# A change to a kernel

A Trainium2 kernel in raw Bass. Each change is traced through the code before it is run; then its result is given, and at the end why.

## The inputs

The reference program's inputs, by name, type and shape:

~~~text
x: float32 [128, 512]
src: int32 [2048]
dst: int32 [2048]
edge_type_8: int32 [2048]
edge_weight: float32 [2048]
edge_weight1: float32 [2048, 1]
L0_gnn_Wk: float32 [512, 256]
L0_gnn_Wq: float32 [512, 256]
L0_gnn_Wv: float32 [512, 512]
L0_gnn_Ek: float32 [2, 256]
L0_gnn_Eq: float32 [2, 256]
L0_gnn_Ev: float32 [2, 512]
L0_gnn_idx_bias: float32 [1]
L0_gnn_idx_mult: float32 [1]
L1_gnn_basis0: float32 [4, 512, 512]
L1_gnn_comp0: float32 [8, 4]
L1_gnn_bias0: float32 [512]
L1_gnn_loop0: float32 [512, 512]
L1_gnn_basis1: float32 [4, 512, 512]
L1_gnn_comp1: float32 [8, 4]
L1_gnn_bias1: float32 [512]
L1_gnn_loop1: float32 [512, 512]
L2_gnn_U: float32 [512, 64]
L2_gnn_s: float32 [64]
L2_gnn_Vt: float32 [64, 512]
L2_gnn_bias: float32 [512]
L3_gnn_W: float32 [512, 512]
L3_gnn_b: float32 [512]
~~~

## The kernel

This version passes the check below.

~~~python
from contextlib import ExitStack
import concourse.bass as bass
from concourse import mybir
ALU = mybir.AluOpType
ACT = mybir.ActivationFunctionType
AX_X = mybir.AxisListType.X
F32 = mybir.dt.float32
F32R = mybir.dt.float32r
I32 = mybir.dt.int32
BF16 = mybir.dt.bfloat16
P = 128
D = 512
DC = D // P
EC = 16
RELS = 8
BASES = 4
HID = 256
RANK = 64
LN_EPS = 1e-5
SCALE = float(D) ** -0.5
RING = 4
BATCH = 4
NB = EC // BATCH
TILES = 2 * (BASES + 1)
RAW = 5
SLOTS = 5
HALF = D // 2
WARM = 30
LO_ON_VECTOR = (3, 4)
NORM, W1, EK, EQ, IDXB, IDXM, COMP0, COMP1, S2, SMALLS = 0, 16, 32, 36, 40, 41, 42, 74, 106, 107
def gnn_stack(nc: bass.Bass, x_d, ints_d, smalls_d, biases_d, ev_d, wkq_d, wv_d, conv_d, u_d, vt_d, w3_d, out_d):
    with ExitStack() as ctx:
        def sb(name, shape, dt=F32):
            return ctx.enter_context(nc.sbuf_tensor(name, shape, dt))
        def psum(name):
            return ctx.enter_context(nc.psum_tensor(name, [P, D], F32))
        def sem(name):
            return ctx.enter_context(nc.semaphore(name))
        ps_t = [psum("ps_t0"), psum("ps_t1")]
        ps_sc = psum("ps_sc")
        ps_x = psum("ps_x")
        ps_a = psum("ps_a")
        ps_b = psum("ps_b")
        ps_c = psum("ps_c")
        ps_o = psum("ps_o")
        m_banks = (ps_o, ps_c)
        turned_banks = ((ps_x, ps_o), (ps_x, ps_t[1]))
        agg_banks = (ps_o, ps_t[0])
        z_banks = (ps_x, ps_t[1])
        l2_banks = (ps_b, ps_t[0])
        l3_banks = (ps_c, ps_o)
        raw = [sb(f"raw{i}", [P, DC, D]) for i in range(RAW)]
        slot = [sb(f"slot{i}", [P, 2, DC, D], F32R) for i in range(SLOTS)]
        u_w = sb("u_w", [P, DC, RANK])
        vt_w = sb("vt_w", [RANK, D])
        bias_b = sb("bias_b", [P, 3, D])
        bias2 = sb("bias2", [1, D])
        ev = sb("ev", [2, D])
        wkq, wv, w3 = raw[0], raw[1], raw[(2 + TILES) % RAW]
        ints = sb("ints", [P, 3, EC], I32)
        smalls = sb("smalls", [P, SMALLS])
        iota = sb("iota", [P, RELS * P])
        ident = sb("ident", [P, P])
        zeros = sb("zeros", [P, HALF], BF16)
        ones = sb("ones", [1, P])
        eq_b = sb("eq_b", [P, 2, 2, P])
        ends = sb("ends", [P, 3, EC])
        norm_hl = sb("norm_hl", [P, 2, EC], F32R)
        gate = sb("gate", [P, 4, EC])
        gate_hl = sb("gate_hl", [P, 2, EC], F32R)
        hb_flat = sb("hb_flat", [P, 2 * BASES * D], F32R)
        src_oh = hb_flat[:, 0:EC * P].rearrange("p (c n) -> p c n", c=EC)
        src_n01 = hb_flat[:, EC * P:2 * EC * P].rearrange("p (k j b n) -> p k j b n", k=2, j=2, b=BATCH)
        src_n2 = sb("src_n2", [P, 2, BATCH, P], F32R)
        src_n = [src_n01[:, 0, :, :, :], src_n01[:, 1, :, :, :], src_n2[:]]
        hb_hl = hb_flat[:].rearrange("p (j b n) -> p j b n", j=2, b=BASES)
        dst_oh = slot[3][:].rearrange("p a c n -> p a (c n)").rearrange("p a (c n) -> p a c n", c=EC)
        dst_lo = slot[2][:, 0, :, :].rearrange("p c n -> p (c n)").rearrange("p (c n) -> p c n", c=EC)
        key_oh = slot[4][:].rearrange("p a c n -> p (a c n)").rearrange("p (r n) -> p r n", r=RING)
        cnt_s = sb("cnt_s", [P, 2, P])
        gate_c = sb("gate_c", [P, P])
        t_sb = sb("t_sb", [P, RELS, P])
        adj = sb("adj", [P, BASES, P])
        adj_hl = [sb(f"adj_hl{l}", [P, 2, BASES, P], F32R) for l in range(2)]
        adj_sum = sb("adj_sum", [P, P])
        adj_t = sb("adj_t", [P, P])
        cnt_i = sb("cnt_i", [P, P])
        norm_adj = sb("norm_adj", [P, P])
        deg = sb("deg", [P, 3])
        x0 = sb("x0", [P, D])
        stats = sb("stats", [P, 8])
        std = sb("std", [P, 4])
        rstd = sb("rstd", [P, 4])
        tot = sb("tot", [P, 4, 2])
        neg_mean = sb("neg_mean", [P, 4])
        ssq = sb("ssq", [P, 4, 2])
        cen = sb("cen", [P, D])
        h_t = sb("h_t", [P, DC, P])
        h_hl = sb("h_hl", [P, 2, DC, P], F32R)
        kq = sb("kq", [P, D])
        kq_t = sb("kq_t", [P, 4, P])
        v_sb = sb("v_sb", [P, D])
        bias_s = sb("bias_s", [P, 2, P])
        att = sb("att", [P, 2, P])
        row_max = sb("row_max", [P, 2])
        prob = sb("prob", [P, P])
        prob_s = sb("prob_s", [P, 2, P])
        row_sum = sb("row_sum", [P, 2])
        gate_mass = sb("gate_mass", [P, 2])
        prob_t = sb("prob_t", [P, P])
        mass_t = sb("mass_t", [2, P])
        x1 = sb("x1", [P, D])
        x1_bias = sb("x1_bias", [P, D])
        x2 = sb("x2", [P, D])
        low = sb("low", [RANK, P])
        scaled, norm_row, norm_t = att, bias_s[:, 0, :], bias_s[:, 1, :]
        h0, h1, squares, loop_sb, x3, x4, z_t = x1, kq, v_sb, v_sb, kq, v_sb, h_t
        names = """ld_ints ld_smalls ld_x ld_bias_b ld_bias2 ld_ev ld_wkq ld_wv ld_u ld_vt ld_w3
            iota_ready ident_ready ones_ready var0 std0 h0_ready h0_turned h_t0 ends_ready norm_hl_ready gate_z gate_e gate_steps
            gate_hl_ready src_rows dst_rows gate_hi_rows gate_lo_rows warm_ready sc_used sc_taken src_n_rows key_rows t_used t_taken
            kq_done kq_taken v_done v_taken kq_turned kq_t_ready
            eq_ready qk_done att_max prob_ready mass_ready p_turned p_t_ready m_done x_ready x1_bias_ready
            mean_ready ssq_ready var_ready std_ready rstd_ready cen_ready turned h_hi h_lo hb_hi hb_lo
            loop_taken adj_mix adj_hi adj_lo agg_done h1_ready conv_done
            adj_sum_ready adj_turned adj_t_ready deg_ready deg_std norm_row_ready norm_t_ready
            norm_turned2 norm_ready scaled_ready z_done z_taken low_done low_taken l2_done
            l3_done x4_ready stored w_used chain_v chain_a chain_g""".split()
        S = {n: sem(n) for n in names}
        ld_tile = [sem(f"ld_tile{k}") for k in range(TILES)]
        hi_ready = sem("hi_ready")
        lo_by_vector = sem("lo_by_vector")
        lo_by_pool = sem("lo_by_pool")
        def lo_wait(eng, k):
            mine = [j for j in range(k + 1) if (j in LO_ON_VECTOR) == (k in LO_ON_VECTOR)]
            eng.wait_ge(lo_by_vector if k in LO_ON_VECTOR else lo_by_pool, len(mine))
        def raw_of(k):
            return raw[(2 + k) % RAW]
        block = ctx.enter_context(nc.Block())
        @block.sync
        def _(sp):
            sp.dma_start(ints[:], ints_d).then_inc(S["ld_ints"], 16)
            sp.dma_start(smalls[:], smalls_d).then_inc(S["ld_smalls"], 16)
            sp.dma_start(x0[:], x_d).then_inc(S["ld_x"], 16)
            sp.dma_start(wkq[:], wkq_d.rearrange("(c p) n -> p c n", p=P)).then_inc(S["ld_wkq"], 16)
            sp.dma_start(wv[:], wv_d.rearrange("(c p) n -> p c n", p=P)).then_inc(S["ld_wv"], 16)
            sp.dma_start(ev[:], ev_d).then_inc(S["ld_ev"], 16)
            for k in range(TILES):
                if k == RAW - 2:
                    sp.wait_ge(S["kq_done"], 1)
                if k == RAW - 1:
                    sp.wait_ge(S["v_done"], 1)
                if k >= RAW:
                    sp.wait_ge(hi_ready, 2 * (k - RAW + 1))
                    lo_wait(sp, k - RAW)
                sp.dma_start(raw_of(k)[:], conv_d[k].rearrange("(c p) n -> p c n", p=P)).then_inc(ld_tile[k], 16)
                if k == 2:
                    for j in range(3):
                        sp.dma_start(bias_b[:, j, :], biases_d[j:j + 1, :].broadcast_to([P, D])).then_inc(S["ld_bias_b"], 16)
                    sp.dma_start(bias2[:], biases_d[3:4, :]).then_inc(S["ld_bias2"], 16)
                    sp.dma_start(u_w[:], u_d.rearrange("(c p) n -> p c n", p=P)).then_inc(S["ld_u"], 16)
                    sp.dma_start(vt_w[:], vt_d).then_inc(S["ld_vt"], 16)
            sp.wait_ge(hi_ready, 2 * (TILES - RAW + 1))
            lo_wait(sp, TILES - RAW)
            sp.dma_start(w3[:], w3_d.rearrange("(c p) n -> p c n", p=P)).then_inc(S["ld_w3"], 16)
            for i in range(2):
                sp.wait_ge(S["x4_ready"], i + 1)
                sp.dma_start(out_d[:, i * HALF:(i + 1) * HALF], x4[:, i * HALF:(i + 1) * HALF]).then_inc(S["stored"], 16)
            sp.wait_ge(S["stored"], 32)
        def slot_free(eng, k):
            if k in (2, 3):
                eng.wait_ge(S["sc_used"], EC)
            if k == 4:
                eng.wait_ge(S["t_used"], EC)
            if k >= SLOTS:
                eng.wait_ge(S["w_used"], k - SLOTS + 1)
        def low_part(eng, k, done):
            eng.wait_ge(hi_ready, 2 * (k + 1))
            slot_free(eng, k)
            eng.tensor_tensor(slot[k % SLOTS][:, 1, :, :].rearrange("p c n -> p (c n)"), raw_of(k)[:].rearrange("p c n -> p (c n)"),
                              slot[k % SLOTS][:, 0, :, :].rearrange("p c n -> p (c n)").bitcast(F32), ALU.subtract).then_inc(done, 1)
        @block.gpsimd
        def _(pool):
            pool.iota(iota[:], pattern=[[1, RELS * P]], base=0, channel_multiplier=0,
                      allow_small_or_imprecise_dtypes=True).then_inc(S["iota_ready"], 1)
            pool.memset(ident[:], 0.0).then_inc(S["chain_g"], 1)
            pool.wait_ge(S["chain_g"], 1)
            pool.affine_select(out=ident[:], in_=ident[:], compare_op=ALU.not_equal, fill=1.0, base=0,
                               pattern=[[-1, P]], channel_multiplier=1).then_inc(S["ident_ready"], 1)
            pool.memset(ones[:], 1.0).then_inc(S["ones_ready"], 1)
            for b in range(NB):
                if b == 0:
                    pool.wait_ge(S["norm_hl_ready"], 2)
                pool.wait_ge(S["src_rows"], b + 1)
                if b >= 3:
                    pool.wait_ge(S["t_used"], BATCH * (b - 2))
                for j in range(2):
                    w = norm_hl[:, j, b * BATCH:(b + 1) * BATCH].bitcast(F32).rearrange("p (b o) -> p b o", o=1)
                    pool.tensor_tensor(src_n[b % 3][:, j, :, :], src_oh[:, b * BATCH:(b + 1) * BATCH, :].bitcast(F32),
                                       w.broadcast_to([P, BATCH, P]), ALU.mult).then_inc(S["src_n_rows"], 1)
            for k in range(TILES):
                if k not in LO_ON_VECTOR:
                    low_part(pool, k, lo_by_pool)
                if k == 2:
                    pool.wait_ge(S["x_ready"], 2)
                    pool.wait_ge(S["ld_bias_b"], 48)
                    pool.tensor_tensor(x1_bias[:], x1[:], bias_b[:, 1, :], ALU.add).then_inc(S["x1_bias_ready"], 1)
        @block.scalar
        def _(act):
            act.wait_ge(S["gate_z"], 1)
            act.activation(gate[:, 1, :], gate[:, 0, :], ACT.Exp, scale=-1.0).then_inc(S["gate_e"], 1)
            act.wait_ge(S["var0"], 2)
            act.activation(std[:, 0:1], stats[:, 7:8], ACT.Sqrt).then_inc(S["std0"], 1)
            def gate_lo(c):
                b = c // BATCH
                act.wait_ge(S["dst_rows"], b + 1)
                if c == 0:
                    act.wait_ge(S["gate_hl_ready"], 2)
                act.activation(dst_lo[:, c, :], dst_oh[:, 0, c, :].bitcast(F32), ACT.Copy,
                               scale=gate_hl[:, 1, c:c + 1].bitcast(F32)).then_inc(S["gate_lo_rows"], 1)
            for c in range(4):
                gate_lo(c)
            act.wait_ge(S["h0_turned"], 1)
            act.activation(h_t[:].rearrange("p c n -> p (c n)"), ps_x[:], ACT.Relu).then_inc(S["h_t0"], 1)
            for c in range(4, EC):
                gate_lo(c)
            act.wait_ge(S["kq_done"], 1)
            act.copy(kq[:], ps_a[:]).then_inc(S["kq_taken"], 1)
            def high_part(k):
                act.wait_ge(ld_tile[k], 16)
                slot_free(act, k)
                for i in range(2):
                    act.copy(slot[k % SLOTS][:, 0, 2 * i:2 * i + 2, :].rearrange("p c n -> p (c n)"),
                             raw_of(k)[:, 2 * i:2 * i + 2, :].rearrange("p c n -> p (c n)")).then_inc(hi_ready, 1)
            act.wait_ge(S["kq_turned"], 1)
            act.copy(kq_t[:].rearrange("p c n -> p (c n)"), ps_x[:]).then_inc(S["kq_t_ready"], 1)
            high_part(0)
            act.wait_ge(S["att_max"], 1)
            act.activation(prob[:], att[:, 1, :], ACT.Exp, bias=row_max[:, 1:2], scale=SCALE,
                           accum_out=row_sum[:, 0:1]).then_inc(S["prob_ready"], 1)
            act.wait_ge(S["v_done"], 1)
            act.copy(v_sb[:], ps_b[:]).then_inc(S["v_taken"], 1)
            act.wait_ge(S["p_turned"], 1)
            act.copy(prob_t[:], ps_x[:, 0:P]).then_inc(S["p_t_ready"], 1)
            act.copy(mass_t[:], ps_x[0:2, P:2 * P]).then_inc(S["p_t_ready"], 1)
            high_part(1)
            def deviation(n, x):
                act.wait_ge(S["mean_ready"], n)
                act.activation(squares[:], x[:], ACT.Square, bias=neg_mean[:, n:n + 1],
                               accum_out=ssq[:, n, 0:1]).then_inc(S["ssq_ready"], 1)
            def root(n):
                act.wait_ge(S["var_ready"], n)
                act.activation(std[:, n:n + 1], ssq[:, n, 1:2], ACT.Sqrt).then_inc(S["std_ready"], 1)
            def turned_high(n):
                for i in range(2):
                    act.wait_ge(S["turned"], 2 * (n - 1) + i + 1)
                    act.activation(h_hl[:, 0, 2 * i:2 * i + 2, :].rearrange("p c n -> p (c n)"), turned_banks[n - 1][i][:, 0:HALF],
                                   ACT.Relu).then_inc(S["h_hi"], 1)
            def basis_high(l, b):
                act.wait_ge(S["w_used"], (BASES + 1) * l + b + 1)
                if l == 1 and b == 0:
                    act.wait_ge(S["agg_done"], 2)
                ps = (ps_a, ps_b)[b % 2]
                if l == 0:
                    act.activation(hb_hl[:, 0, b, :], ps[:], ACT.Copy, scale=rstd[:, 1:2]).then_inc(S["hb_hi"], 1)
                else:
                    act.copy(hb_hl[:, 0, b, :], ps[:]).then_inc(S["hb_hi"], 1)
            act.wait_ge(S["m_done"], 2)
            deviation(1, x1)
            turned_high(1)
            root(1)
            act.wait_ge(S["t_used"], EC)
            for i in range(2):
                act.copy(t_sb[:, 4 * i:4 * i + 4, :].rearrange("p r n -> p (r n)"), ps_t[i][:]).then_inc(S["t_taken"], 1)
            high_part(2)
            high_part(3)
            act.wait_ge(S["rstd_ready"], 1)
            basis_high(0, 0)
            high_part(4)
            basis_high(0, 1)
            high_part(5)
            basis_high(0, 2)
            act.wait_ge(S["adj_mix"], BASES * RELS)
            act.copy(adj_hl[0][:, 0, :, :].rearrange("p b n -> p (b n)"), adj[:].rearrange("p b n -> p (b n)")).then_inc(S["adj_hi"], 1)
            basis_high(0, 3)
            high_part(6)
            act.wait_ge(S["deg_ready"], 1)
            act.activation(deg[:, 1:2], deg[:, 0:1], ACT.Sqrt).then_inc(S["deg_std"], 1)
            turned_high(2)
            high_part(7)
            basis_high(1, 0)
            high_part(8)
            basis_high(1, 1)
            high_part(9)
            basis_high(1, 2)
            act.wait_ge(S["adj_mix"], 2 * BASES * RELS)
            act.copy(adj_hl[1][:, 0, :, :].rearrange("p b n -> p (b n)"), adj[:].rearrange("p b n -> p (b n)")).then_inc(S["adj_hi"], 1)
            basis_high(1, 3)
            def take_z(n):
                for i in range(2):
                    act.wait_ge(S["z_done"], 2 * (n - 1) + i + 1)
                    act.copy(z_t[:, 2 * i:2 * i + 2, :].rearrange("p c n -> p (c n)"), z_banks[i][:, 0:HALF]).then_inc(S["z_taken"], 1)
            deviation(2, x2)
            root(2)
            take_z(1)
            act.wait_ge(S["low_done"], 1)
            act.activation(low[:], ps_a[0:RANK, 0:P], ACT.Copy, scale=smalls[0:RANK, S2:S2 + 1]).then_inc(S["low_taken"], 1)
            deviation(3, x3)
            root(3)
            take_z(2)
        @block.vector
        def _(dve):
            chain = [0]
            def link(ins):
                chain[0] += 1
                ins.then_inc(S["chain_v"], 1)
                dve.wait_ge(S["chain_v"], chain[0])
            def spread(a):
                return a.rearrange("p (b o) -> p b o", o=1).broadcast_to([P, BATCH, P])
            def batch_rows(b, part):
                cs = slice(b * BATCH, (b + 1) * BATCH)
                columns = iota[:, 0:P].rearrange("p (o n) -> p o n", o=1).broadcast_to([P, BATCH, P])
                if part == 0:
                    dve.tensor_tensor(src_oh[:, cs, :], columns, spread(ends[:, 0, cs]), ALU.is_equal).then_inc(S["src_rows"], 1)
                if part == 1:
                    dve.tensor_tensor(dst_oh[:, 0, cs, :], columns, spread(ends[:, 1, cs]), ALU.is_equal).then_inc(S["dst_rows"], 1)
                if part == 2:
                    dve.wait_ge(S["dst_rows"], b + 1)
                    dve.tensor_tensor(dst_oh[:, 1, cs, :], dst_oh[:, 0, cs, :].bitcast(F32),
                                      spread(gate_hl[:, 0, cs].bitcast(F32)), ALU.mult).then_inc(S["gate_hi_rows"], 1)
            def type_rows(c):
                if c >= RING:
                    dve.wait_ge(S["t_used"], c - RING + 1)
                dve.tensor_scalar(key_oh[:, c % RING, :], iota[:], ends[:, 2, c:c + 1], None, ALU.is_equal).then_inc(S["key_rows"], 1)
            dve.memset(zeros[:], 0.0).then_inc(S["warm_ready"], 1)
            dve.wait_ge(S["ld_ints"], 16)
            dve.tensor_copy(ends[:, 0:2, :], ints[:, 0:2, :]).then_inc(S["ends_ready"], 1)
            dve.scalar_tensor_tensor(ends[:, 2, :], ints[:, 2, :], float(P), ints[:, 1, :], ALU.mult, ALU.add).then_inc(S["ends_ready"], 1)
            dve.wait_ge(S["iota_ready"], 1)
            dve.wait_ge(S["ends_ready"], 1)
            batch_rows(0, 0)
            dve.wait_ge(S["ld_smalls"], 16)
            dve.tensor_scalar(gate[:, 0, :], smalls[:, W1:W1 + EC], smalls[:, IDXB:IDXB + 1], smalls[:, IDXM:IDXM + 1],
                              ALU.subtract, ALU.mult).then_inc(S["gate_z"], 1)
            dve.tensor_copy(norm_hl[:, 0, :], smalls[:, NORM:NORM + EC]).then_inc(S["norm_hl_ready"], 1)
            dve.wait_ge(S["ld_x"], 16)
            link(dve.bn_stats(stats[:, 0:6], x0[:]))
            dve.bn_aggr(stats[:, 6:8], stats[:, 0:6]).then_inc(S["var0"], 1)
            dve.tensor_tensor(norm_hl[:, 1, :], smalls[:, NORM:NORM + EC], norm_hl[:, 0, :].bitcast(F32),
                              ALU.subtract).then_inc(S["norm_hl_ready"], 1)
            dve.wait_ge(S["gate_e"], 1)
            dve.tensor_scalar(gate[:, 2, :], gate[:, 1, :], 3e38, 1.0, ALU.min, ALU.add).then_inc(S["gate_steps"], 1)
            dve.wait_ge(S["var0"], 1)
            dve.tensor_scalar(stats[:, 7:8], stats[:, 7:8], LN_EPS, None, ALU.add).then_inc(S["var0"], 1)
            dve.wait_ge(S["gate_steps"], 1)
            dve.reciprocal(gate[:, 3, :], gate[:, 2, :]).then_inc(S["gate_steps"], 1)
            dve.wait_ge(S["gate_steps"], 2)
            dve.tensor_copy(gate_hl[:, 0, :], gate[:, 3, :]).then_inc(S["gate_hl_ready"], 1)
            dve.wait_ge(S["std0"], 1)
            dve.reciprocal(rstd[:, 0:1], std[:, 0:1]).then_inc(S["gate_steps"], 1)
            dve.wait_ge(S["gate_hl_ready"], 1)
            dve.tensor_tensor(gate_hl[:, 1, :], gate[:, 3, :], gate_hl[:, 0, :].bitcast(F32), ALU.subtract).then_inc(S["gate_hl_ready"], 1)
            dve.wait_ge(S["gate_steps"], 3)
            dve.tensor_scalar(h0[:], x0[:], stats[:, 6:7], rstd[:, 0:1], ALU.subtract, ALU.mult).then_inc(S["h0_ready"], 1)
            batch_rows(0, 1)
            batch_rows(0, 2)
            for b in range(1, NB):
                for part in range(3):
                    batch_rows(b, part)
            for t in range(2):
                dve.tensor_copy(eq_b[:, :, t, :], smalls[:, EQ + t:EQ + 4:2].rearrange("p (c o) -> p c o", o=1)
                                .broadcast_to([P, 2, P])).then_inc(S["eq_ready"], 1)
            dve.wait_ge(S["ends_ready"], 2)
            type_rows(0)
            dve.wait_ge(S["sc_used"], EC)
            link(dve.tensor_copy(cnt_s[:].rearrange("p a n -> p (a n)"), ps_sc[:, 0:2 * P]))
            dve.tensor_tensor(gate_c[:], cnt_s[:, 0, :], cnt_s[:, 1, :], ALU.subtract).then_inc(S["sc_taken"], 1)
            dve.wait_ge(S["qk_done"], 1)
            dve.wait_ge(S["sc_taken"], 1)
            dve.scalar_tensor_tensor(bias_s[:, 0, :], ps_c[:, P:2 * P], ps_c[:, 3 * P:3 * P + 1], cnt_s[:, 1, :], ALU.add, ALU.mult)
            link(dve.scalar_tensor_tensor(bias_s[:, 1, :], ps_c[:, 2 * P:3 * P], ps_c[:, 3 * P + 1:3 * P + 2], gate_c[:], ALU.add, ALU.mult))
            link(dve.scalar_tensor_tensor(att[:, 0, :], ps_c[:, 0:P], 2.0, bias_s[:, 0, :], ALU.mult, ALU.add))
            link(dve.tensor_tensor_reduce(out=att[:, 1, :], in0=att[:, 0, :], in1=bias_s[:, 1, :], scale=1.0, scalar=-3e38,
                                          op0=ALU.add, op1=ALU.max, accum_out=row_max[:, 0:1]))
            dve.tensor_scalar(row_max[:, 1:2], row_max[:, 0:1], -SCALE, None, ALU.mult).then_inc(S["att_max"], 1)
            for c in range(1, 4):
                type_rows(c)
            dve.wait_ge(S["prob_ready"], 1)
            dve.tensor_tensor_reduce(out=prob_s[:, 0, :], in0=prob[:], in1=cnt_s[:, 1, :], scale=1.0, scalar=0.0,
                                     op0=ALU.mult, op1=ALU.add, accum_out=gate_mass[:, 0:1]).then_inc(S["mass_ready"], 1)
            dve.tensor_tensor_reduce(out=prob_s[:, 1, :], in0=prob[:], in1=gate_c[:], scale=1.0, scalar=0.0,
                                     op0=ALU.mult, op1=ALU.add, accum_out=gate_mass[:, 1:2]).then_inc(S["mass_ready"], 1)
            link(dve.reciprocal(row_sum[:, 1:2], row_sum[:, 0:1]))
            type_rows(4)
            def center(n, x, relu):
                dve.wait_ge(S["x_ready"], 2 * n)
                dve.tensor_scalar(neg_mean[:, n:n + 1], tot[:, n, 0:1], tot[:, n, 1:2], -1.0 / D, ALU.add, ALU.mult).then_inc(S["mean_ready"], 1)
                dve.wait_ge(S["mean_ready"], n)
                for i in range(2):
                    h = slice(i * HALF, (i + 1) * HALF)
                    dve.tensor_scalar(cen[:, h], x[:, h], neg_mean[:, n:n + 1], 0.0 if relu else None, ALU.add,
                                      ALU.max if relu else ALU.bypass).then_inc(S["cen_ready"], 1)
            def variance(n):
                dve.wait_ge(S["ssq_ready"], n)
                dve.tensor_scalar(ssq[:, n, 1:2], ssq[:, n, 0:1], 1.0 / D, LN_EPS, ALU.mult, ALU.add).then_inc(S["var_ready"], 1)
            def inverse(n):
                dve.wait_ge(S["std_ready"], n)
                dve.reciprocal(rstd[:, n:n + 1], std[:, n:n + 1]).then_inc(S["rstd_ready"], 1)
            def turned_low(n):
                for i in range(2):
                    dve.wait_ge(S["h_hi"], 2 * (n - 1) + i + 1)
                    dve.scalar_tensor_tensor(h_hl[:, 1, 2 * i:2 * i + 2, :].rearrange("p c n -> p (c n)"), turned_banks[n - 1][i][:, 0:HALF],
                                             0.0, h_hl[:, 0, 2 * i:2 * i + 2, :].rearrange("p c n -> p (c n)").bitcast(F32),
                                             ALU.max, ALU.subtract).then_inc(S["h_lo"], 1)
            def basis_low(l, b):
                dve.wait_ge(S["hb_hi"], BASES * l + b + 1)
                dve.wait_ge(S["rstd_ready"], 1)
                ps = (ps_a, ps_b)[b % 2]
                dve.scalar_tensor_tensor(hb_hl[:, 1, b, :], ps[:], rstd[:, 1:2] if l == 0 else 1.0, hb_hl[:, 0, b, :].bitcast(F32),
                                         ALU.mult, ALU.subtract).then_inc(S["hb_lo"], 1)
            def mix(l, rels):
                if l == 1 and 0 in rels:
                    dve.wait_ge(S["adj_hi"], 1)
                    dve.wait_ge(S["adj_lo"], 1)
                comp = (COMP0, COMP1)[l]
                for r in rels:
                    if r > 0:
                        dve.wait_ge(S["adj_mix"], BASES * (RELS * l + r))
                    for b in range(BASES):
                        k = comp + r * BASES + b
                        if r == 0:
                            ins = dve.tensor_scalar(adj[:, b, :], t_sb[:, r, :], smalls[:, k:k + 1], None, ALU.mult)
                        else:
                            ins = dve.scalar_tensor_tensor(adj[:, b, :], t_sb[:, r, :], smalls[:, k:k + 1], adj[:, b, :], ALU.mult, ALU.add)
                        ins.then_inc(S["adj_mix"], 1)
            def mix_low(l):
                dve.wait_ge(S["adj_hi"], l + 1)
                dve.tensor_tensor(adj_hl[l][:, 1, :, :].rearrange("p b n -> p (b n)"), adj[:].rearrange("p b n -> p (b n)"),
                                  adj_hl[l][:, 0, :, :].rearrange("p b n -> p (b n)").bitcast(F32), ALU.subtract).then_inc(S["adj_lo"], 1)
            for i in range(2):
                h = slice(i * HALF, (i + 1) * HALF)
                dve.wait_ge(S["m_done"], i + 1)
                dve.scalar_tensor_tensor(x1[:, h], m_banks[i][:, 0:HALF], row_sum[:, 1:2], x0[:, h], ALU.mult, ALU.add,
                                         accum_out=tot[:, 1, i:i + 1]).then_inc(S["x_ready"], 1)
            center(1, x1, False)
            type_rows(5)
            type_rows(6)
            turned_low(1)
            variance(1)
            type_rows(7)
            inverse(1)
            for c in range(8, EC):
                type_rows(c)
            dve.wait_ge(S["t_taken"], 2)
            mix(0, range(0, 2))
            low_part(dve, 3, lo_by_vector)
            basis_low(0, 0)
            mix(0, range(2, 4))
            basis_low(0, 1)
            low_part(dve, 4, lo_by_vector)
            mix(0, range(4, 6))
            basis_low(0, 2)
            mix(0, range(6, 8))
            basis_low(0, 3)
            mix_low(0)
            dve.wait_ge(S["w_used"], BASES + 1)
            dve.wait_ge(S["ld_bias_b"], 48)
            dve.scalar_tensor_tensor(loop_sb[:], ps_c[:], rstd[:, 1:2], bias_b[:, 0, :], ALU.mult, ALU.add).then_inc(S["loop_taken"], 1)
            dve.scalar_tensor_tensor(cnt_i[:], cnt_s[:, 0, :], 1.0, ident[:], ALU.mult, ALU.add, accum_out=deg[:, 0:1]).then_inc(S["deg_ready"], 1)
            dve.wait_ge(S["loop_taken"], 1)
            for i in range(2):
                h = slice(i * HALF, (i + 1) * HALF)
                dve.wait_ge(S["agg_done"], i + 1)
                dve.tensor_tensor(h1[:, h], agg_banks[i][:, 0:HALF], loop_sb[:, h], ALU.add).then_inc(S["h1_ready"], 1)
            turned_low(2)
            mix(1, range(0, 4))
            dve.wait_ge(S["deg_std"], 1)
            link(dve.reciprocal(deg[:, 2:3], deg[:, 1:2]))
            dve.tensor_scalar(norm_row, cnt_i[:], deg[:, 2:3], None, ALU.mult).then_inc(S["norm_row_ready"], 1)
            basis_low(1, 0)
            dve.tensor_reduce(adj_sum[:], t_sb[:].rearrange("p r n -> p n r"), AX_X, ALU.add).then_inc(S["adj_sum_ready"], 1)
            mix(1, range(4, 6))
            basis_low(1, 1)
            mix(1, range(6, 8))
            basis_low(1, 2)
            basis_low(1, 3)
            mix_low(1)
            dve.wait_ge(S["adj_turned"], 1)
            dve.tensor_copy(adj_t[:], ps_sc[:, 0:P]).then_inc(S["adj_t_ready"], 1)
            dve.tensor_scalar(norm_t, ps_sc[:, P:2 * P], deg[:, 2:3], None, ALU.mult).then_inc(S["norm_t_ready"], 1)
            dve.wait_ge(S["x1_bias_ready"], 1)
            dve.wait_ge(S["w_used"], TILES)
            dve.tensor_tensor(loop_sb[:], ps_c[:], x1_bias[:], ALU.add).then_inc(S["loop_taken"], 1)
            dve.wait_ge(S["loop_taken"], 2)
            for i in range(2):
                h = slice(i * HALF, (i + 1) * HALF)
                dve.wait_ge(S["conv_done"], i + 1)
                dve.scalar_tensor_tensor(x2[:, h], agg_banks[i][:, 0:HALF], 1.0, loop_sb[:, h], ALU.mult, ALU.add,
                                         accum_out=tot[:, 2, i:i + 1]).then_inc(S["x_ready"], 1)
            center(2, x2, True)
            variance(2)
            inverse(2)
            dve.wait_ge(S["rstd_ready"], 2)
            dve.wait_ge(S["adj_t_ready"], 1)
            dve.tensor_scalar(scaled[:, 0, :], adj_t[:], rstd[:, 2:3], None, ALU.mult).then_inc(S["scaled_ready"], 1)
            dve.wait_ge(S["norm_turned2"], 1)
            dve.tensor_copy(norm_adj[:], ps_sc[:, 2 * P:3 * P]).then_inc(S["norm_ready"], 1)
            for i in range(2):
                h = slice(i * HALF, (i + 1) * HALF)
                dve.wait_ge(S["l2_done"], i + 1)
                dve.scalar_tensor_tensor(x3[:, h], l2_banks[i][:, 0:HALF], 0.0, x2[:, h], ALU.max, ALU.add,
                                         accum_out=tot[:, 3, i:i + 1]).then_inc(S["x_ready"], 1)
            center(3, x3, True)
            variance(3)
            inverse(3)
            dve.wait_ge(S["rstd_ready"], 3)
            dve.wait_ge(S["norm_ready"], 1)
            dve.tensor_scalar(scaled[:, 1, :], norm_adj[:], rstd[:, 3:4], None, ALU.mult).then_inc(S["scaled_ready"], 1)
            for i in range(2):
                h = slice(i * HALF, (i + 1) * HALF)
                dve.wait_ge(S["l3_done"], i + 1)
                dve.scalar_tensor_tensor(x4[:, h], l3_banks[i][:, 0:HALF], 0.0, x3[:, h], ALU.max, ALU.add).then_inc(S["x4_ready"], 1)
        @block.tensor
        def _(pe):
            def dense(out, acts, w, cols=slice(0, D), start=True, stop=True):
                for c in range(DC):
                    last = pe.matmul(out, acts[:, c, :], w[:, c, cols], start=start and c == 0, stop=stop and c == DC - 1)
                return last
            def turn(src, done, banks):
                n = DC // len(banks)
                for i, bank in enumerate(banks):
                    for c in range(n):
                        last = pe.transpose(bank[:, c * P:(c + 1) * P], src[:, (i * n + c) * P:(i * n + c + 1) * P], ident[:])
                    last.then_inc(done, 1)
            def type_sums(c):
                b = c // BATCH
                pe.wait_ge(S["src_n_rows"], 2 * (b + 1))
                pe.wait_ge(S["key_rows"], c + 1)
                for j in range(2):
                    for i in range(2):
                        last = pe.matmul(ps_t[i][:], src_n[b % 3][:, j, c % BATCH, :], key_oh[:, c % RING, i * 512:(i + 1) * 512],
                                         start=(c == 0 and j == 0), stop=(c == EC - 1 and j == 1))
                last.then_inc(S["t_used"], 1)
            def gate_sums(b):
                for c in range(BATCH * b, BATCH * (b + 1)):
                    s = src_oh[:, c, :]
                    d = dst_oh[:, :, c, :]
                    pe.wait_ge(S["gate_hi_rows"], b + 1)
                    if c < EC - 1:
                        pe.matmul(ps_sc[:, 0:2 * P], s, d, start=(c == 0), stop=False)
                    pe.wait_ge(S["gate_lo_rows"], c + 1)
                    last = pe.matmul(ps_sc[:, P:2 * P], s, dst_lo[:, c, :], start=False, stop=False)
                    if c == EC - 1:
                        last = pe.matmul(ps_sc[:, 0:2 * P], s, d, start=False, stop=True)
                    last.then_inc(S["sc_used"], 1)
            pe.wait_ge(S["warm_ready"], 1)
            for _ in range(WARM):
                pe.matmul(ps_o[:, 0:HALF], zeros[:, 0:P], zeros[:], start=True, stop=True)
            pe.wait_ge(S["ident_ready"], 1)
            pe.wait_ge(S["h0_ready"], 1)
            turn(h0, S["h0_turned"], [ps_x])
            gate_sums(0)
            pe.wait_ge(S["h_t0"], 1)
            pe.wait_ge(S["ld_wkq"], 16)
            dense(ps_a[:], h_t, wkq).then_inc(S["kq_done"], 1)
            gate_sums(1)
            gate_sums(2)
            pe.wait_ge(S["kq_taken"], 1)
            turn(kq, S["kq_turned"], [ps_x])
            gate_sums(3)
            pe.wait_ge(S["kq_t_ready"], 1)
            pe.wait_ge(S["eq_ready"], 2)
            pe.wait_ge(S["ld_smalls"], 16)
            for c in range(2):
                pe.matmul(ps_c[:, 0:P], kq_t[:, 2 + c, :], kq_t[:, c, :], start=(c == 0), stop=(c == 1))
            for t in range(2):
                for c in range(2):
                    pe.matmul(ps_c[:, (1 + t) * P:(2 + t) * P], eq_b[:, c, t, :], kq_t[:, c, :], start=(c == 0), stop=(c == 1))
            for c in range(2):
                last = pe.matmul(ps_c[:, 3 * P:3 * P + 2], kq_t[:, 2 + c, :], smalls[:, EK + 2 * c:EK + 2 * c + 2],
                                 start=(c == 0), stop=(c == 1))
            last.then_inc(S["qk_done"], 1)
            pe.wait_ge(S["ld_wv"], 16)
            dense(ps_b[:], h_t, wv).then_inc(S["v_done"], 1)
            pe.wait_ge(S["prob_ready"], 1)
            pe.transpose(ps_x[:, 0:P], prob[:], ident[:])
            pe.wait_ge(S["mass_ready"], 2)
            pe.transpose(ps_x[0:2, P:2 * P], gate_mass[:], ident[:]).then_inc(S["p_turned"], 1)
            type_sums(0)
            pe.wait_ge(S["p_t_ready"], 2)
            pe.wait_ge(S["v_taken"], 1)
            pe.wait_ge(S["ld_ev"], 16)
            for i in range(2):
                h = slice(i * HALF, (i + 1) * HALF)
                pe.matmul(m_banks[i][:, 0:HALF], prob_t[:], v_sb[:, h], start=True, stop=False)
                pe.matmul(m_banks[i][:, 0:HALF], mass_t[:], ev[:, h], start=False, stop=True).then_inc(S["m_done"], 1)
            for c in range(1, 4):
                type_sums(c)
            pe.wait_ge(S["cen_ready"], 2)
            turn(cen, S["turned"], turned_banks[0])
            for c in range(4, EC):
                type_sums(c)
            def split_dense(out, k, l, start=True, stop=True):
                w = slot[k % SLOTS]
                pe.wait_ge(hi_ready, 2 * (k + 1))
                lo_wait(pe, k)
                for c in range(DC):
                    if c % 2 == 0:
                        pe.wait_ge(S["h_lo"], 2 * l + c // 2 + 1)
                    pe.matmul(out[:], h_hl[:, 0, c, :], w[:, 0, c, :], start=start and c == 0, stop=False)
                    pe.matmul(out[:], h_hl[:, 0, c, :], w[:, 1, c, :], start=False, stop=False)
                    last = pe.matmul(out[:], h_hl[:, 1, c, :], w[:, 0, c, :], start=False, stop=stop and c == DC - 1)
                last.then_inc(S["w_used"], 1)
            def bases(l):
                for b in range(BASES):
                    if l == 1 or b >= 2:
                        pe.wait_ge(S["hb_lo"], BASES * l + b - 1)
                    split_dense((ps_a, ps_b)[b % 2], (BASES + 1) * l + b, l)
            def aggregate(l, done):
                for i in range(2):
                    h = slice(i * HALF, (i + 1) * HALF)
                    for b in range(BASES):
                        pe.wait_ge(S["hb_lo"], BASES * l + b + 1)
                        pe.wait_ge(S["adj_lo"], l + 1)
                        a, m = adj_hl[l], hb_hl
                        out = agg_banks[i][:, 0:HALF]
                        pe.matmul(out, a[:, 0, b, :], m[:, 0, b, h], start=(b == 0), stop=False)
                        pe.matmul(out, a[:, 0, b, :], m[:, 1, b, h], start=False, stop=False)
                        last = pe.matmul(out, a[:, 1, b, :], m[:, 0, b, h], start=False, stop=(b == BASES - 1))
                    last.then_inc(done, 1)
            bases(0)
            split_dense(ps_c, 4, 0)
            aggregate(0, S["agg_done"])
            pe.wait_ge(S["h1_ready"], 2)
            turn(h1, S["turned"], turned_banks[1])
            bases(1)
            pe.wait_ge(S["adj_sum_ready"], 1)
            pe.wait_ge(S["norm_row_ready"], 1)
            pe.transpose(ps_sc[:, 0:P], adj_sum[:], ident[:])
            pe.transpose(ps_sc[:, P:2 * P], norm_row, ident[:]).then_inc(S["adj_turned"], 1)
            split_dense(ps_c, 9, 1)
            aggregate(1, S["conv_done"])
            pe.wait_ge(S["norm_t_ready"], 1)
            pe.wait_ge(S["adj_t_ready"], 1)
            pe.transpose(ps_sc[:, 2 * P:3 * P], norm_t, ident[:]).then_inc(S["norm_turned2"], 1)
            def gather(n):
                pe.wait_ge(S["scaled_ready"], n - 1)
                pe.wait_ge(S["cen_ready"], 2 * n)
                for c in range(DC):
                    last = pe.matmul(z_banks[c // 2][:, (c % 2) * P:(c % 2 + 1) * P], cen[:, c * P:(c + 1) * P], scaled[:, n - 2, :],
                                     start=True, stop=True)
                    if c % 2:
                        last.then_inc(S["z_done"], 1)
            pe.wait_ge(S["ones_ready"], 1)
            pe.wait_ge(S["ld_bias2"], 16)
            pe.wait_ge(S["ld_u"], 16)
            pe.wait_ge(S["ld_vt"], 16)
            gather(2)
            for c in range(DC):
                pe.wait_ge(S["z_taken"], c // 2 + 1)
                last = pe.matmul(ps_a[0:RANK, 0:P], u_w[:, c, :], z_t[:, c, :], start=(c == 0), stop=(c == DC - 1))
            last.then_inc(S["low_done"], 1)
            for i in range(2):
                pe.matmul(l2_banks[i][:, 0:HALF], ones[:], bias2[:, i * HALF:(i + 1) * HALF], start=True, stop=False)
            pe.wait_ge(S["low_taken"], 1)
            for i in range(2):
                h = slice(i * HALF, (i + 1) * HALF)
                pe.matmul(l2_banks[i][:, 0:HALF], low[:], vt_w[:, h], start=False, stop=True).then_inc(S["l2_done"], 1)
            pe.wait_ge(S["norm_ready"], 1)
            pe.wait_ge(S["ld_bias_b"], 48)
            for i in range(2):
                pe.matmul(l3_banks[i][:, 0:HALF], norm_adj[:], bias_b[:, 2, i * HALF:(i + 1) * HALF], start=True, stop=False)
            gather(3)
            pe.wait_ge(S["ld_w3"], 16)
            for i in range(2):
                h = slice(i * HALF, (i + 1) * HALF)
                pe.wait_ge(S["z_taken"], 4)
                dense(l3_banks[i][:, 0:HALF], z_t, w3, cols=h, start=False).then_inc(S["l3_done"], 1)
def kernel(**inputs):
    import numpy as np
    import concourse.bacc as bacc
    from concourse.bass_utils import run_bass_kernel_spmd
    i = {k: np.asarray(v) for k, v in inputs.items()}
    def rows(a):
        return np.broadcast_to(a.reshape(1, -1), (P, a.size))
    def halves(a):
        return a.reshape(2, 2, P).transpose(2, 1, 0).reshape(P, 4)
    pad = np.zeros((P, 1), np.float32)
    pad[:RANK, 0] = i["L2_gnn_s"]
    arrays = {
        "x": i["x"],
        "ints": np.stack([i[k].reshape(P, EC) for k in ("src", "dst", "edge_type_8")], axis=1),
        "smalls": np.concatenate([
            i["edge_weight"].reshape(P, EC), i["edge_weight1"].reshape(P, EC), halves(i["L0_gnn_Ek"]), halves(i["L0_gnn_Eq"]),
            rows(i["L0_gnn_idx_bias"]), rows(i["L0_gnn_idx_mult"]), rows(i["L1_gnn_comp0"]), rows(i["L1_gnn_comp1"]), pad], axis=1),
        "biases": np.stack([i["L1_gnn_bias0"], i["L1_gnn_bias1"], i["L3_gnn_b"], i["L2_gnn_bias"]]),
        "ev": i["L0_gnn_Ev"],
        "wkq": np.concatenate([i["L0_gnn_Wk"], i["L0_gnn_Wq"]], axis=1),
        "wv": i["L0_gnn_Wv"],
        "conv": np.concatenate([i["L1_gnn_basis0"], i["L1_gnn_loop0"][None], i["L1_gnn_basis1"], i["L1_gnn_loop1"][None]]),
        "u": i["L2_gnn_U"],
        "vt": i["L2_gnn_Vt"],
        "w3": i["L3_gnn_W"].T,
    }
    nc = bacc.Bacc("TRN2", target_bir_lowering=False, num_devices=1)
    args, maps = [], {}
    for name, a in arrays.items():
        a = np.ascontiguousarray(a)
        maps[f"in_{name}"] = a
        args.append(nc.dram_tensor(f"in_{name}", a.shape, mybir.dt.from_np(a.dtype), kind="ExternalInput").ap())
    args.append(nc.dram_tensor("out_0", (P, D), F32, kind="ExternalOutput").ap())
    gnn_stack(nc, *args)
    r = run_bass_kernel_spmd(nc, [maps], core_ids=[0])
    return r.results[0]["out_0"]
~~~

## The check

Each version is built for the chip and then run in the instruction-level simulator with its race detector on. The run must end, and the outputs must be finite and agree with the reference within bounds. A version can fail by a data race, a semaphore race, a deadlock, NaN or inf, wrong values, a read of memory that it has not written, or a refusal by the build. The simulator fills memory that was never written with NaN and refuses most reads of bytes that still belong to an earlier tile. The race detector takes semaphore waits and drains, with what follows from them, as order. Queue order serves between TensorE's matmuls and transposes, except in the row-tile case below; on another engine it does not order a compute instruction's write after an earlier compute instruction's read, whatever the distance. It also counts as data races, when nothing orders them, two engines on one PSUM bank and 32-partition quadrant, reads included; two matmuls from different row tiles of one tiling mode into one bank and quadrant; and two Pool instructions in which different Q7 cores both read or both write the same 16 partitions, the cores being counted from each operand's start partition. A wait on an engine's compute instruction covers its earlier compute instructions. Most reads of SBUF or PSUM bytes last written under another tensor's name are refused, padding included.

## Change 1, to the kernel above

~~~diff
--- before.py
+++ after.py
@@ -25,8 +25,8 @@
 RAW = 5
 SLOTS = 5
 HALF = D // 2
-WARM = 30
-LO_ON_VECTOR = (3, 4)
+WARM = 25
+LO_ON_VECTOR = (3, 7)
 NORM, W1, EK, EQ, IDXB, IDXM, COMP0, COMP1, S2, SMALLS = 0, 16, 32, 36, 40, 41, 42, 74, 106, 107
 def gnn_stack(nc: bass.Bass, x_d, ints_d, smalls_d, biases_d, ev_d, wkq_d, wv_d, conv_d, u_d, vt_d, w3_d, out_d):
     with ExitStack() as ctx:
@@ -89,6 +89,7 @@
         deg = sb("deg", [P, 3])
         x0 = sb("x0", [P, D])
         stats = sb("stats", [P, 8])
+        table = sb("table", [P, 2])
         std = sb("std", [P, 4])
         rstd = sb("rstd", [P, 4])
         tot = sb("tot", [P, 4, 2])
@@ -116,7 +117,7 @@
         scaled, norm_row, norm_t = att, bias_s[:, 0, :], bias_s[:, 1, :]
         h0, h1, squares, loop_sb, x3, x4, z_t = x1, kq, v_sb, v_sb, kq, v_sb, h_t
         names = """ld_ints ld_smalls ld_x ld_bias_b ld_bias2 ld_ev ld_wkq ld_wv ld_u ld_vt ld_w3
-            iota_ready ident_ready ones_ready var0 std0 h0_ready h0_turned h_t0 ends_ready norm_hl_ready gate_z gate_e gate_steps
+            iota_ready ident_ready ones_ready var0 std0 table_ready h0_ready h0_turned h_t0 ends_ready norm_hl_ready gate_z gate_e gate_steps
             gate_hl_ready src_rows dst_rows gate_hi_rows gate_lo_rows warm_ready sc_used sc_taken src_n_rows key_rows t_used t_taken
             kq_done kq_taken v_done v_taken kq_turned kq_t_ready
             eq_ready qk_done att_max prob_ready mass_ready p_turned p_t_ready m_done x_ready x1_bias_ready
@@ -153,7 +154,7 @@
                     sp.wait_ge(hi_ready, 2 * (k - RAW + 1))
                     lo_wait(sp, k - RAW)
                 sp.dma_start(raw_of(k)[:], conv_d[k].rearrange("(c p) n -> p c n", p=P)).then_inc(ld_tile[k], 16)
-                if k == 2:
+                if k == 4:
                     for j in range(3):
                         sp.dma_start(bias_b[:, j, :], biases_d[j:j + 1, :].broadcast_to([P, D])).then_inc(S["ld_bias_b"], 16)
                     sp.dma_start(bias2[:], biases_d[3:4, :]).then_inc(S["ld_bias2"], 16)
@@ -192,15 +193,17 @@
                     pool.wait_ge(S["norm_hl_ready"], 2)
                 pool.wait_ge(S["src_rows"], b + 1)
                 if b >= 3:
+                    low_part(pool, 0, lo_by_pool)
+                    low_part(pool, 1, lo_by_pool)
                     pool.wait_ge(S["t_used"], BATCH * (b - 2))
                 for j in range(2):
                     w = norm_hl[:, j, b * BATCH:(b + 1) * BATCH].bitcast(F32).rearrange("p (b o) -> p b o", o=1)
                     pool.tensor_tensor(src_n[b % 3][:, j, :, :], src_oh[:, b * BATCH:(b + 1) * BATCH, :].bitcast(F32),
                                        w.broadcast_to([P, BATCH, P]), ALU.mult).then_inc(S["src_n_rows"], 1)
-            for k in range(TILES):
+            for k in range(2, TILES):
                 if k not in LO_ON_VECTOR:
                     low_part(pool, k, lo_by_pool)
-                if k == 2:
+                if k == 4:
                     pool.wait_ge(S["x_ready"], 2)
                     pool.wait_ge(S["ld_bias_b"], 48)
                     pool.tensor_tensor(x1_bias[:], x1[:], bias_b[:, 1, :], ALU.add).then_inc(S["x1_bias_ready"], 1)
@@ -210,6 +213,8 @@
             act.activation(gate[:, 1, :], gate[:, 0, :], ACT.Exp, scale=-1.0).then_inc(S["gate_e"], 1)
             act.wait_ge(S["var0"], 2)
             act.activation(std[:, 0:1], stats[:, 7:8], ACT.Sqrt).then_inc(S["std0"], 1)
+            act.wait_ge(S["gate_e"], 1)
+            act.activation(table[:, 0:1], gate[:, 1, 0:1], ACT.Exp).then_inc(S["table_ready"], 1)
             def gate_lo(c):
                 b = c // BATCH
                 act.wait_ge(S["dst_rows"], b + 1)
@@ -225,24 +230,27 @@
                 gate_lo(c)
             act.wait_ge(S["kq_done"], 1)
             act.copy(kq[:], ps_a[:]).then_inc(S["kq_taken"], 1)
-            def high_part(k):
+            def high_part(k, halves=(0, 1)):
                 act.wait_ge(ld_tile[k], 16)
                 slot_free(act, k)
-                for i in range(2):
+                for i in halves:
                     act.copy(slot[k % SLOTS][:, 0, 2 * i:2 * i + 2, :].rearrange("p c n -> p (c n)"),
                              raw_of(k)[:, 2 * i:2 * i + 2, :].rearrange("p c n -> p (c n)")).then_inc(hi_ready, 1)
             act.wait_ge(S["kq_turned"], 1)
             act.copy(kq_t[:].rearrange("p c n -> p (c n)"), ps_x[:]).then_inc(S["kq_t_ready"], 1)
             high_part(0)
+            high_part(1, [0])
             act.wait_ge(S["att_max"], 1)
             act.activation(prob[:], att[:, 1, :], ACT.Exp, bias=row_max[:, 1:2], scale=SCALE,
                            accum_out=row_sum[:, 0:1]).then_inc(S["prob_ready"], 1)
+            high_part(1, [1])
             act.wait_ge(S["v_done"], 1)
             act.copy(v_sb[:], ps_b[:]).then_inc(S["v_taken"], 1)
             act.wait_ge(S["p_turned"], 1)
             act.copy(prob_t[:], ps_x[:, 0:P]).then_inc(S["p_t_ready"], 1)
             act.copy(mass_t[:], ps_x[0:2, P:2 * P]).then_inc(S["p_t_ready"], 1)
-            high_part(1)
+            act.wait_ge(S["std0"], 1)
+            act.activation(table[:, 1:2], std[:, 0:1], ACT.Sqrt).then_inc(S["table_ready"], 1)
             def deviation(n, x):
                 act.wait_ge(S["mean_ready"], n)
                 act.activation(squares[:], x[:], ACT.Square, bias=neg_mean[:, n:n + 1],
@@ -268,29 +276,29 @@
             deviation(1, x1)
             turned_high(1)
             root(1)
-            act.wait_ge(S["t_used"], EC)
-            for i in range(2):
-                act.copy(t_sb[:, 4 * i:4 * i + 4, :].rearrange("p r n -> p (r n)"), ps_t[i][:]).then_inc(S["t_taken"], 1)
+            act.wait_ge(S["deg_ready"], 1)
+            act.activation(deg[:, 1:2], deg[:, 0:1], ACT.Sqrt).then_inc(S["deg_std"], 1)
             high_part(2)
             high_part(3)
+            act.wait_ge(S["t_used"], EC)
+            for i in range(2):
+                act.copy(t_sb[:, 4 * i:4 * i + 4, :].rearrange("p r n -> p (r n)"), ps_t[i][:]).then_inc(S["t_taken"], 1)
+            high_part(4)
             act.wait_ge(S["rstd_ready"], 1)
             basis_high(0, 0)
-            high_part(4)
+            high_part(5)
             basis_high(0, 1)
-            high_part(5)
+            high_part(6)
             basis_high(0, 2)
+            high_part(7)
+            basis_high(0, 3)
             act.wait_ge(S["adj_mix"], BASES * RELS)
             act.copy(adj_hl[0][:, 0, :, :].rearrange("p b n -> p (b n)"), adj[:].rearrange("p b n -> p (b n)")).then_inc(S["adj_hi"], 1)
-            basis_high(0, 3)
-            high_part(6)
-            act.wait_ge(S["deg_ready"], 1)
-            act.activation(deg[:, 1:2], deg[:, 0:1], ACT.Sqrt).then_inc(S["deg_std"], 1)
+            high_part(8)
             turned_high(2)
-            high_part(7)
+            high_part(9)
             basis_high(1, 0)
-            high_part(8)
             basis_high(1, 1)
-            high_part(9)
             basis_high(1, 2)
             act.wait_ge(S["adj_mix"], 2 * BASES * RELS)
             act.copy(adj_hl[1][:, 0, :, :].rearrange("p b n -> p (b n)"), adj[:].rearrange("p b n -> p (b n)")).then_inc(S["adj_hi"], 1)
@@ -370,10 +378,12 @@
                 dve.tensor_copy(eq_b[:, :, t, :], smalls[:, EQ + t:EQ + 4:2].rearrange("p (c o) -> p c o", o=1)
                                 .broadcast_to([P, 2, P])).then_inc(S["eq_ready"], 1)
             dve.wait_ge(S["ends_ready"], 2)
-            type_rows(0)
+            for c in range(3):
+                type_rows(c)
             dve.wait_ge(S["sc_used"], EC)
             link(dve.tensor_copy(cnt_s[:].rearrange("p a n -> p (a n)"), ps_sc[:, 0:2 * P]))
             dve.tensor_tensor(gate_c[:], cnt_s[:, 0, :], cnt_s[:, 1, :], ALU.subtract).then_inc(S["sc_taken"], 1)
+            type_rows(3)
             dve.wait_ge(S["qk_done"], 1)
             dve.wait_ge(S["sc_taken"], 1)
             dve.scalar_tensor_tensor(bias_s[:, 0, :], ps_c[:, P:2 * P], ps_c[:, 3 * P:3 * P + 1], cnt_s[:, 1, :], ALU.add, ALU.mult)
@@ -382,15 +392,12 @@
             link(dve.tensor_tensor_reduce(out=att[:, 1, :], in0=att[:, 0, :], in1=bias_s[:, 1, :], scale=1.0, scalar=-3e38,
                                           op0=ALU.add, op1=ALU.max, accum_out=row_max[:, 0:1]))
             dve.tensor_scalar(row_max[:, 1:2], row_max[:, 0:1], -SCALE, None, ALU.mult).then_inc(S["att_max"], 1)
-            for c in range(1, 4):
-                type_rows(c)
             dve.wait_ge(S["prob_ready"], 1)
             dve.tensor_tensor_reduce(out=prob_s[:, 0, :], in0=prob[:], in1=cnt_s[:, 1, :], scale=1.0, scalar=0.0,
                                      op0=ALU.mult, op1=ALU.add, accum_out=gate_mass[:, 0:1]).then_inc(S["mass_ready"], 1)
             dve.tensor_tensor_reduce(out=prob_s[:, 1, :], in0=prob[:], in1=gate_c[:], scale=1.0, scalar=0.0,
                                      op0=ALU.mult, op1=ALU.add, accum_out=gate_mass[:, 1:2]).then_inc(S["mass_ready"], 1)
             link(dve.reciprocal(row_sum[:, 1:2], row_sum[:, 0:1]))
-            type_rows(4)
             def center(n, x, relu):
                 dve.wait_ge(S["x_ready"], 2 * n)
                 dve.tensor_scalar(neg_mean[:, n:n + 1], tot[:, n, 0:1], tot[:, n, 1:2], -1.0 / D, ALU.add, ALU.mult).then_inc(S["mean_ready"], 1)
@@ -442,30 +449,36 @@
                 dve.scalar_tensor_tensor(x1[:, h], m_banks[i][:, 0:HALF], row_sum[:, 1:2], x0[:, h], ALU.mult, ALU.add,
                                          accum_out=tot[:, 1, i:i + 1]).then_inc(S["x_ready"], 1)
             center(1, x1, False)
+            type_rows(4)
             type_rows(5)
-            type_rows(6)
             turned_low(1)
             variance(1)
+            dve.scalar_tensor_tensor(cnt_i[:], cnt_s[:, 0, :], 1.0, ident[:], ALU.mult, ALU.add, accum_out=deg[:, 0:1]).then_inc(S["deg_ready"], 1)
+            type_rows(6)
+            inverse(1)
             type_rows(7)
-            inverse(1)
+            dve.wait_ge(S["deg_std"], 1)
+            link(dve.reciprocal(deg[:, 2:3], deg[:, 1:2]))
+            dve.tensor_scalar(norm_row, cnt_i[:], deg[:, 2:3], None, ALU.mult).then_inc(S["norm_row_ready"], 1)
             for c in range(8, EC):
                 type_rows(c)
+            low_part(dve, 3, lo_by_vector)
+            dve.wait_ge(S["t_taken"], 1)
+            mix(0, range(0, 3))
+            basis_low(0, 0)
+            mix(0, [3])
             dve.wait_ge(S["t_taken"], 2)
-            mix(0, range(0, 2))
-            low_part(dve, 3, lo_by_vector)
-            basis_low(0, 0)
-            mix(0, range(2, 4))
+            mix(0, [4])
             basis_low(0, 1)
-            low_part(dve, 4, lo_by_vector)
-            mix(0, range(4, 6))
+            mix(0, range(5, 7))
             basis_low(0, 2)
-            mix(0, range(6, 8))
+            mix(0, [7])
             basis_low(0, 3)
             mix_low(0)
+            low_part(dve, 7, lo_by_vector)
             dve.wait_ge(S["w_used"], BASES + 1)
             dve.wait_ge(S["ld_bias_b"], 48)
             dve.scalar_tensor_tensor(loop_sb[:], ps_c[:], rstd[:, 1:2], bias_b[:, 0, :], ALU.mult, ALU.add).then_inc(S["loop_taken"], 1)
-            dve.scalar_tensor_tensor(cnt_i[:], cnt_s[:, 0, :], 1.0, ident[:], ALU.mult, ALU.add, accum_out=deg[:, 0:1]).then_inc(S["deg_ready"], 1)
             dve.wait_ge(S["loop_taken"], 1)
             for i in range(2):
                 h = slice(i * HALF, (i + 1) * HALF)
@@ -473,9 +486,6 @@
                 dve.tensor_tensor(h1[:, h], agg_banks[i][:, 0:HALF], loop_sb[:, h], ALU.add).then_inc(S["h1_ready"], 1)
             turned_low(2)
             mix(1, range(0, 4))
-            dve.wait_ge(S["deg_std"], 1)
-            link(dve.reciprocal(deg[:, 2:3], deg[:, 1:2]))
-            dve.tensor_scalar(norm_row, cnt_i[:], deg[:, 2:3], None, ALU.mult).then_inc(S["norm_row_ready"], 1)
             basis_low(1, 0)
             dve.tensor_reduce(adj_sum[:], t_sb[:].rearrange("p r n -> p n r"), AX_X, ALU.add).then_inc(S["adj_sum_ready"], 1)
             mix(1, range(4, 6))
~~~

### Trace

1. Hunks in order.
 - `WARM` 30 to 25: `ps_o` warm matmuls. `LO_ON_VECTOR` becomes (3, 7): `lo_by_vector`/`lo_by_pool` counts.
 - New `table` [P,2] and semaphore `table_ready`.
 - SP: the bias, `u_w` and `vt_w` loads follow tile 4.
 - Pool: low parts 0 and 1 precede the last `src_n` batch; the loop starts at 2; `x1_bias` follows low part 4.
 - ACT: two dummy activations into `table`; tile 1's high part is split around the softmax; deg square root, `t_sb` copies and high parts are reordered.
 - DVE: `type_rows` moved; `cnt_i`, `deg` and `norm_row` moved earlier; mixes regrouped; low part 7 replaces 4.

2. Space. Raw, slots and u_w through ev give 40960 + 81920 + 13312 = 136192 B. ints through gate_hl bring 145196; hb_flat and src_n2 165676; cnt_s through norm_adj 183596; x0 and cen 187692; h_t, h_hl, kq, kq_t, v_sb 199980; bias_s through mass_t 204588; x1, x1_bias, x2 and low 211244. Small columns add about 180, and `table` adds 8. The sum, about 211432, is below the usable size of about 208 KiB on the Trainium skill's SBUF page. It fits.

3. Low-part counts. `lo_wait` counts members up to k. Pool issues 0,1,2,4,5,6,8,9, which yields counts 1 to 8; k=4 needs 4 and k=9 needs 8. DVE issues 3 then 7: counts 1 and 2. For SP, tile 8 goes to raw[0], last held by tile 3, and waits vector count 1; tile 9 goes to raw[1], held by tile 4, and waits pool count 4. The w3 load into raw[2] waits `hi_ready` 12 and pool count 5, which covers tile 5. The indices match the issue orders.

4. Can Pool's early `low_part(pool, 1, ...)` block a needed `src_n` batch? It waits `hi_ready` 4, so ACT must run `high_part(1, [1])`, after `prob` and `att_max`. That needs `qk_done`, `kq` and the gate sums, none of which use `src_n` batch 3. Batches 0 to 2 are already written, enough for `type_sums` 0 to 11. Batch 3 then waits `t_used` 4, supplied by sums 0 to 3. No cycle.

5. Key ring. Rows 0,1,2 now precede `sc_used`, row 3 comes before `qk_done`; the ring has four places, so none waits. Row 4 waits `t_used` 1 after `center(1)`; PE does sum 0 before the m matmuls. Row 5 waits `t_used` 2, from sum 1 before `turn(cen)`. Rows 6 and 7 wait 3 and 4, also before the turn. Row 8 waits 5: sum 4 needs `key_rows` 5 and `src_n_rows` 4. Row 15 waits 12; sum 11 needs batch 2. All supplied. Slot 4's first tile write still waits `t_used` 16.

6. Mid-section liveness. ACT runs root(1), then `deg_ready`. DVE issues variance(1), then the deg instruction, then row 6 and inverse(1), which waits `std_ready`. ACT's root needs only `var_ready`. DVE later waits `deg_std`, which ACT gives before high part 2. Then low part 3 waits `hi_ready` 8; ACT reaches high parts 2 and 3 with only `sc_used` and tile loads, before its `t_used` 16 wait. DVE has issued row 15 by then, so the sums finish, then `t_taken`.

7. Basis 0. ACT: high 4, basis_high(0,0) at `w_used` 1, high 5 (slot 0, `w_used` 1), basis 1 at 2, high 6 (needs 2), basis 2 at 3, high 7 (needs 3), basis 3 at 4. Tile 7 load needs pool count 3, from low 2, needing `hi_ready` 6. PE's b=2 waits `hb_lo` 1 and b=3 waits 2; DVE's basis_low(0,0) follows mix 0 to 2 and basis_low(0,1) follows mix 4. DVE mix 7 precedes basis_low(0,3), so `adj_mix` 32 is met before ACT's `adj_hi`, and mix_low(0) then runs. Low 7 waits `hi_ready` 16, already issued by ACT before basis 3. High 8 needs `w_used` 4, high 9 needs 5; tile 9 needs low 4, which waited on high 4. Layer 1 starts with basis_high(1,0) at `w_used` 6. No cycle appears.

8. Partial `t_taken`. `mix(0, range(0, 3))` and mix 3 read relations 0 to 3; ACT's first copy is `4 * i:4 * i + 4` with i=0. Relations 4 and up come after `t_taken` 2. The increments come from one engine; ScalarE is strict FIFO on the tensor-engine page.

9. Split tile 1. Does `hi_ready` 3 ever stand for a whole tile? Every waiter uses even values; 4 arrives only with chunk [1]. ACT issues 0,0,1,1 in order.

10. Slot reuse. High 2 and 3 write over `dst_lo` and `dst_oh`; `slot_free` waits `sc_used` 16, and PE's increments follow `gate_hi_rows` and `gate_lo_rows`, hence the DVE and ACT reads. Low 7 writes slot 2's second half with `w_used` 3. Ordered.

11. Moved deg chain. `cnt_i` reads `ident`, a Pool product with no direct DVE wait: PE waits `ident_ready` before its sums, and DVE waits `sc_used`, so it follows. `cnt_s` was linked. `norm_row` is `bias_s[:, 0, :]`: its last reader, the att step, is in `link`, so the overwrite is ordered. `cnt_i` and `deg[:, 0:1]` are complete through `deg_ready` to ACT to `deg_std`; `deg[:, 2:3]` is linked. No later write hits `bias_s[:, 0, :]` before PE's transpose. The removed late `deg_std` wait leaves `loop_sb` guarded: `ssq_ready` 1 orders ACT's squares, and the second write follows `h1_ready`, PE's turn and `h_hi`.

12. `x1_bias` later. It reads `x1`; h1 is `kq`, so nothing overwrites `x1` after `center`. DVE still waits `x1_bias_ready`. The bias loads need `v_done`, which does not depend on them.

13. PSUM. The later `t_sb` copy holds `ps_t`; PE next writes `ps_t[0]` in aggregate after `adj_lo`, and `ps_t[1]` in `turn(h1)`, later still. `basis_low` still waits `hb_hi` per bank, and PE still waits `hb_lo` before the next basis goes into it, so ACT and DVE do not meet on one. Fewer warm matmuls change no data.

14. Dummies. `table[:, 0:1]` reads `gate[:, 1, 0:1]` after `gate_e`; `table[:, 1:2]` reads `std[:, 0:1]` after `std0`. Both sources are written, both outputs disjoint and never read; `table_ready` has no waiter. Question: can Exp of an exponential overflow? It needs exp(-z) above about 88, z below about -4.5. The code clamps at 3e38 only on the gate path, so an infinity here would be unclamped. The inputs are not printed; ordinary edge weights in moderate range would not reach it. It stays a small risk.

15. Weighing. No ordering or liveness fault was found; the remaining exposure is infinity in `table`. The riskiest new access is the early `norm_row` write, closed by `link(dve.scalar_tensor_tensor(att[:, 0, :], ...` and the `deg_std` wait. The forecast is a pass.

Verdict before the run: it passes the check (chance of passing: 84 in 100).

### Result

The version produced NaN or inf.

~~~text
NonfiniteError: dt.float32@gate_set+16:[[64, 128], [1, 1]]_acted has 2 nonfinite elements, 1.5625%
~~~

## Trying a fix

Step 14 found it. `gate_set+16` is `gate[:, 1, 0:1]`: row step 64 is 4 × `EC`, offset 16 is `EC`, and 2 of 128 values are 1.5625%. The dummy Exp needs a bounded exponent; negating the nonnegative source supplies it.

~~~diff
--- before.py
+++ after.py
@@ -215,5 +215,5 @@
             act.activation(std[:, 0:1], stats[:, 7:8], ACT.Sqrt).then_inc(S["std0"], 1)
             act.wait_ge(S["gate_e"], 1)
-            act.activation(table[:, 0:1], gate[:, 1, 0:1], ACT.Exp).then_inc(S["table_ready"], 1)
+            act.activation(table[:, 0:1], gate[:, 1, 0:1], ACT.Exp, scale=-1.0).then_inc(S["table_ready"], 1)
             def gate_lo(c):
                 b = c // BATCH
~~~

The source is itself an exponential, so with `scale=-1.0` the exponent is at most zero and the result lies between 0 and 1. The call stays an Exp after the Sqrt, with the same wait, semaphore and space. The `std` dummy takes the root of a finite nonnegative value. The remaining risk is a hidden ordering fault among the moved `deg`, `mix` and low-part instructions, which this early stop kept from running; the recounted waits support a pass. Chance of passing: 88 in 100.

The patched version passed the check.

The pass confirms that the nonfinite value is gone and that the moved `deg`, `mix` and low-part instructions, which the first run had not reached, hold under the check; the patched version was not run on a chip. The patch removes the value that the check refused: the exponent is never positive, even for an infinite source. By the code, `out_d` gets the same values with and without the patch, because nothing reads `table`; so it satisfies the check and does not mend a wrong output. It gives up nothing of the change, since the Exp keeps its place, wait and semaphore.

## Why change 1 failed

The deciding rule comes from the stated check: outputs must be finite, and a version also fails by NaN or inf. The message shows that an activation's own result counts, even one that nothing reads. Before the change the only Exp on gate values was the first one, and `3e38, 1.0, ALU.min, ALU.add` clamped its result.

No line reads `table`, so by the code the infinity cannot reach `out_d`.

The trace in hindsight. Step 14 went wrong. It found the line, the operand and the threshold, "z below about -4.5", then closed with "ordinary edge weights in moderate range would not reach it". That range was assumed; nothing printed bounds `edge_weight1`, `L0_gnn_idx_bias` or `L0_gnn_idx_mult`. The code pointed the other way: z is a difference times a per-model multiplier, `ALU.subtract, ALU.mult`, and `gate[:, 2, :]` is made with a clamp at 3e38, which shows that very large exp(-z) was provided for. A second Exp lowers the safe limit of -z from about 88.7 to about 4.49, and one partition of 128 suffices.

Step 14's "never read" for `table` is right but is no defence, because the check covers an activation's own result. Step 15 kept the infinity as "the remaining exposure", yet weighed it lightly and named `norm_row` as the riskiest new access. The space sum in step 2, the counts in steps 3 and 5 and the low-part thresholds in step 7 recount correctly, and the patched version passed with them unchanged.

To carry over. When a dummy activation is added to load a table, check that its function stays finite on the operand it borrows, above all an Exp of a value that is itself an Exp, even if its output is never read. A known constant as operand, or a scale whose sign bounds the argument, settles it.
